# A change to a kernel

A Trainium2 kernel in Tile. Each change is traced through the code before it is run; then its result is given, and at the end why.

## The inputs

The reference program's inputs, by name, type and shape:

~~~text
x: float32 [64, 1024, 14, 14]
L0_conv_w1: float32 [256, 1024, 1, 1]
L0_conv_b1: float32 [256]
L0_conv_g1: float32 [256]
L0_conv_be1: float32 [256]
L0_conv_w2: float32 [256, 256, 3, 3]
L0_conv_b2: float32 [256]
L0_conv_g2: float32 [256]
L0_conv_be2: float32 [256]
L0_conv_w3: float32 [1024, 256, 1, 1]
L0_conv_b3: float32 [1024]
L0_conv_g3: float32 [1024]
L0_conv_be3: float32 [1024]
L0_conv_residual_scale: float32 [1]
L1_conv_w1: float32 [256, 1024, 1, 1]
L1_conv_b1: float32 [256]
L1_conv_g1: float32 [256]
L1_conv_be1: float32 [256]
L1_conv_w2: float32 [256, 256, 3, 3]
L1_conv_b2: float32 [256]
L1_conv_g2: float32 [256]
L1_conv_be2: float32 [256]
L1_conv_w3: float32 [1024, 256, 1, 1]
L1_conv_b3: float32 [1024]
L1_conv_g3: float32 [1024]
L1_conv_be3: float32 [1024]
L1_conv_residual_scale: float32 [1]
~~~

## The kernel

This version passes the check below.

~~~python
import itertools
from contextlib import ExitStack
from functools import partial
import concourse.bass as bass
import concourse.tile as tile
from concourse import masks, mybir
from concourse._compat import with_exitstack
FP = mybir.dt.float32
AF = mybir.ActivationFunctionType
ALU = mybir.AluOpType
P = 128
N, C, H, W = 64, 1024, 14, 14
HW = H * W
M = 256
CS = C // P
MS = M // P
G = 2
T = N // G
PX = G * HW
WH = W // 2
EPS = 1e-5
NPX = N * HW
CH = 2
NT = NPX // (CH * P)
NZT = 4
LAG = 14
GI = 8
NG = N // GI
GPX = GI * HW
RT, NF = 4, 6
LINE = GI * W
BUFS = dict(u=3, t=3, r=4, sums=4, diffs=2, v=2, ms=3, f=2)
PARTS = 5
FOUR = 3, 4
NKS = [4 if i in FOUR else 5 for i in range(NF)]
NK = max(NKS)
D0, D1D2, D3, D1, D2 = range(5)
D0M2, SUM, DIFF, D3M1 = range(4)
B1, G1, BE1, B2, G2, BE2 = (MS * i for i in range(6))
B3, G3, BE3 = (6 * MS + CS * i for i in range(3))
RS = 6 * MS + 3 * CS
NPAR = RS + 1
NROW = M
@with_exitstack
def bottlenecks(ctx: ExitStack, tc: tile.TileContext, x, w1s, w2s, w3s, pars, out):
    nc = tc.nc
    keep = ctx.enter_context(tc.tile_pool(name="keep", bufs=1))
    small = ctx.enter_context(tc.tile_pool(name="small", bufs=2))
    dram = ctx.enter_context(tc.tile_pool(name="dram", bufs=1, space=bass.MemoryType.DRAM))
    y_all = keep.tile([P, MS, NPX], FP, tag="y", name="y")
    y_grp = y_all.rearrange("p s (g h l) -> p s g h l", g=NG, h=H)
    mids = [dram.tile([P, CS * PX], FP, tag=f"mid{t}", name=f"mid{t}") for t in range(T)]
    us = [
        [dram.tile([P, MS, MS, NKS[i], P], FP, tag=f"u{b}_{i}", name=f"u{b}_{i}") for i in range(NF)]
        for b in range(2)
    ]
    def two(t, s):
        j = t % (GI // G)
        return y_grp[:, s, t // (GI // G), :, j * G * W : (j + 1) * G * W]
    class Psum:
        def __init__(self, scope, cycle, **bufs):
            self.pool = scope.enter_context(tc.tile_pool(name="psum", bufs=1, space=bass.MemoryType.PSUM))
            self.cycle, self.bufs = itertools.cycle(cycle), bufs
        def tile(self, n=PX, tag=None):
            tag = tag or next(self.cycle)
            return self.pool.tile([P, 512], FP, tag=tag, name=tag, bufs=self.bufs.get(tag, 1))[:, :n]
    def load_x(pool, b, t, parts=1):
        xt = pool.tile([P, CS, PX], FP, tag="x", name=f"x_{b}_{t}")
        n = CS // parts
        for i in range(parts):
            nc.sync.dma_start(
                out=xt[:, i * n : (i + 1) * n, :].rearrange("p s f -> p (s f)"),
                in_=(x[t] if b == 0 else mids[t])[:, i * n * PX : (i + 1) * n * PX],
            )
        return xt
    def load_w1(pool, b):
        w = pool.tile([P, MS, 2, CS // 2, P], FP, tag="w1", name=f"w1_{b}")
        for h in range(2):
            for o in range(MS):
                nc.scalar.dma_start(out=w[:, o, h], in_=w1s[b][:, o, h])
        return w
    def combine(pool, name, a):
        s = [pool.tile(a[0][0].shape, FP, tag=f"{name}s{i}", name=f"{name}s{i}") for i in range(4)]
        tc.keep_in_program_order(nc.vector.tensor_add(s[0], a[1][0], a[1][1]))
        nc.vector.tensor_sub(s[1], s[0], a[0][0])
        tc.keep_in_program_order(nc.vector.tensor_sub(s[2], a[0][0], a[1][0]))
        nc.vector.tensor_sub(s[3], a[0][1], s[1])
        return a, s
    def combine_w1(pool, w):
        return combine(pool, "w1", [[w[:, o, h] for h in range(2)] for o in range(MS)])
    def combine_w3(pool, w):
        n = CS // 2
        return combine(pool, "w3", [[w[:, s, o * n : (o + 1) * n] for s in range(MS)] for o in range(2)])
    def load_w3(pool, b):
        w = pool.tile([P, MS, CS, P], FP, tag="w3", name=f"w3_{b}")
        nc.sync.dma_start(out=w, in_=w3s[b])
        return w
    def matmul(*args, **kw):
        tc.keep_in_program_order(nc.tensor.matmul(*args, **kw))
    def filters(b, s, o, spare):
        first, second = spare
        w = 3 * P
        g = first[:, : 3 * w].rearrange("p (r m) -> p r m", r=3)
        even, quad = first[:, 3 * w : 4 * w], first[:, 4 * w : 5 * w]
        nc.sync.dma_start(out=g, in_=w2s[b][:, s, o])
        tc.keep_in_program_order(nc.vector.tensor_add(even, g[:, 0], g[:, 2]))
        nc.scalar.activation(even, even, AF.Copy, scale=-1.0 / 6)
        tc.keep_in_program_order(
            nc.vector.scalar_tensor_tensor(quad, g[:, 2], 4.0, g[:, 0], ALU.mult, ALU.add)
        )
        nc.scalar.activation(quad, quad, AF.Copy, scale=1.0 / 24)
        n = NK * P
        rest = first[:, 5 * w + n :]
        bases = {1: (even, -1.0 / 6), 2: (even, 1.0 / 6), 3: (quad, 1.0 / 12), 4: (quad, -1.0 / 12)}
        for i in range(NF):
            u = second[:, (i - 1) * n :] if i in bases else first[:, 3 * w :][:, (2 * w if i == 0 else 0) :]
            u = u[:, : NKS[i] * P].rearrange("p (k m) -> p k m", k=NKS[i])
            row, by = g[:, 0 if i == 0 else 2], 0.25 if i == 0 else 1.0
            if i in bases:
                base, by = bases[i]
                row = rest[:, :w] if i in FOUR else u[:, 0:3, :].rearrange("p k m -> p (k m)")
                nc.vector.scalar_tensor_tensor(row, g[:, 1], by, base, ALU.mult, ALU.add)
                by = 1.0
            if i in FOUR:
                r0, r1, r2 = (row[:, k * P : (k + 1) * P] for k in range(3))
                ends = rest[:, w : w + P]
                nc.vector.tensor_add(ends, r0, r2)
                nc.vector.tensor_add(u[:, SUM], ends, r1)
                nc.vector.tensor_sub(u[:, DIFF], ends, r1)
                nc.scalar.activation(u[:, SUM : DIFF + 1], u[:, SUM : DIFF + 1], AF.Copy, scale=0.5 * by)
                nc.scalar.activation(u[:, D0M2], r0, AF.Copy, scale=-by)
                nc.scalar.activation(u[:, D3M1], r2, AF.Copy, scale=by)
            else:
                if i not in bases:
                    nc.scalar.activation(u[:, 0:3, :].rearrange("p k m -> p (k m)"), row, AF.Copy, scale=by)
                nc.vector.tensor_sub(
                    u[:, D1 : D2 + 1], u[:, D0 : D3 + 1 : D3 - D0], u[:, D1D2 : D1D2 + 1].to_broadcast([P, 2, P])
                )
            nc.gpsimd.dma_start(out=us[b][i][:, s, o], in_=u)
    class Seven:
        def bank(self, tag):
            return self.psum.tile(self.n, self.prefix + tag)
        def p1(self):
            self.y = self.bank("y")
            yield from self.product(self.y, self.a[0][0], self.b[0][0], True)
            self.after1()
        def p2(self):
            self.x = self.bank("x")
            yield from self.product(self.x, self.a[0][1], self.b[1][0], True)
            self.after2()
        def p3(self):
            yield from self.product(self.p, self.s[3], self.b[1][1], False)
            self.after3()
        def p4(self):
            yield from self.product(self.y, self.a[1][1], self.t4, False)
            self.after4()
        def p5(self):
            self.p = self.bank("p")
            yield from self.product(self.p, self.s[0], self.t1, True)
            self.after5()
        def p6(self):
            yield from self.product(self.y, self.s[1], self.t2, False)
            self.after6()
        def p7(self):
            yield from self.product(self.y, self.s[2], self.t3, False)
            self.after7()
    def stream(items):
        before = None
        for now in items:
            yield from now.p1()
            if before is not None:
                yield from before.p3()
                yield from before.p4()
            yield from now.p6()
            if before is not None:
                before.end()
            yield from now.p2()
            yield from now.p5()
            yield from now.p7()
            before = now
        yield from before.p3()
        yield from before.p4()
        before.end()
    def act(*args, **kw):
        tc.keep_in_program_order(nc.scalar.activation(*args, **kw))
    class Conv1(Seven):
        prefix = "a"
        def __init__(self, psum, pool, xs, ts, w1, par, stats):
            self.psum, self.pool, self.ts, self.par, self.stats = psum, pool, ts, par, stats
            self.a, self.s = w1
            self.n = n = len(xs) * PX // 2
            px = [slice(0, n)] * 2 if len(xs) == 2 else [slice(0, n), slice(n, 2 * n)]
            self.b = [
                [xt[:, h * CS // 2 : (h + 1) * CS // 2, p] for xt, p in zip((xs[0], xs[-1]), px)] for h in range(2)
            ]
        def sum(self, i):
            return self.pool.tile([P, CS // 2, self.n], FP, tag=f"at{i}", name=f"at{i}")
        def product(self, bank, w, b, start):
            n = CS // 2
            for i in range(n):
                matmul(bank, w[:, i, :], b[:, i, :], start=start and i == 0, stop=i == n - 1, skip_group_check=True)
                yield
        def saved(self, tag):
            v = self.pool.tile([P, self.n], FP, tag=tag, name=tag)
            act(v, self.y, AF.Copy)
            return v
        def end(self):
            if self.ts[-1] == T - 1 - len(self.ts):
                summarize(self.stats, T // 2 - 1, T - len(self.ts), PX)
        def result(self, o, i, bank, more=None):
            bias = self.par[:, B1 + o : B1 + o + 1]
            if len(self.ts) == 2:
                y = whole = two(self.ts[i], o)
            else:
                whole = two(self.ts[0], o)
                y = whole[:, i * H // 2 : (i + 1) * H // 2]
            ps, more = (v and v.rearrange("p (h l) -> p h l", l=G * W) for v in (bank, more))
            if more is None:
                act(y, ps, AF.Identity, bias=bias)
            else:
                nc.vector.scalar_tensor_tensor(y, ps, bias, more, ALU.add, ALU.add)
            if len(self.ts) == 2 or o != i:
                nc.vector.bn_stats(self.stats[:, o, self.ts[i % len(self.ts)], :], whole)
        def after1(self):
            self.u1 = self.saved("au1")
            self.t1, self.t2, self.t3 = (self.sum(i) for i in range(1, 4))
            nc.vector.tensor_sub(self.t3, self.b[1][1], self.b[0][1])
            nc.vector.tensor_add(self.t2, self.t3, self.b[0][0])
            nc.vector.tensor_sub(self.t1, self.b[0][1], self.b[0][0])
        def after2(self):
            self.result(0, 0, self.x, self.u1)
        def after3(self):
            self.result(0, 1, self.p, self.u2)
        def after4(self):
            self.result(1, 0, self.y)
        def after5(self):
            pass
        def after6(self):
            self.u2 = self.saved("au2")
            self.t4 = self.sum(4)
            nc.vector.tensor_sub(self.t4, self.b[1][0], self.t2)
        def after7(self):
            self.result(1, 1, self.p, self.saved("au3"))
    class Conv3(Seven):
        prefix = "c"
        def __init__(self, psum, pool, xt, q, ys, sums, w3, aff, to):
            self.psum, self.pool, self.xt, self.n = psum, pool, xt, PX // 2
            self.o, self.to = (q, q + CS // 2), to
            (a, s), (self.scale, self.shift) = w3, aff
            self.a, self.s = [[w[:, q] for w in row] for row in a], [w[:, q] for w in s]
            self.b, (self.t1, self.t2, self.t3, self.t4) = ys, sums
            self.u12 = pool.tile([P, PX], FP, tag="cu12", name="cu12", bufs=2)
        def product(self, bank, w, b, start):
            matmul(
                bank.rearrange("p (h l) -> p h l", l=G * W), w, b, start=start, stop=True, skip_group_check=True
            )
            yield
        def saved(self, v, row):
            o = self.o[row]
            act(v, self.y, AF.Identity, scale=self.scale[:, o : o + 1])
            return v
        def part(self, row, i):
            return self.xt[:, self.o[row], i * self.n : (i + 1) * self.n]
        def add(self, row, i, bank):
            o, v = self.o[row], self.part(row, i)
            nc.vector.scalar_tensor_tensor(v, bank, self.scale[:, o : o + 1], v, ALU.mult, ALU.add)
        def relu(self, row):
            o = self.o[row]
            v = self.xt[:, o, :]
            act(v, v, AF.Relu, bias=self.shift[:, o : o + 1])
        def after1(self):
            self.saved(self.u12[:, : self.n], 0)
        def after6(self):
            self.saved(self.u12[:, self.n :], 0)
        def after2(self):
            self.add(0, 0, self.x)
        def after5(self):
            self.add(1, 1, self.p)
        def after7(self):
            u3 = self.saved(self.pool.tile([P, self.n], FP, tag="cu3", name="cu3", bufs=2), 1)
            nc.gpsimd.tensor_add(self.part(1, 1), self.part(1, 1), u3)
        def after3(self):
            self.add(0, 1, self.p)
            v = self.xt[:, self.o[0], :]
            nc.gpsimd.tensor_add(v, v, self.u12)
        def after4(self):
            self.add(1, 0, self.y)
        def end(self):
            for row in range(2):
                self.relu(row)
            if self.to is not None:
                nc.scalar.dma_start(out=self.to, in_=self.xt.rearrange("p s f -> p (s f)"))
    def plain_conv1(psum, t, xt, a, par, stats):
        banks = [psum.tile() for o in range(MS)]
        for h in range(2):
            for o, ps in enumerate(banks):
                for s in range(CS // 2):
                    matmul(ps, a[o][h][:, s], xt[:, h * CS // 2 + s], start=h + s == 0, stop=h + s == CS // 2)
        for o, ps in enumerate(banks):
            y = two(t, o)
            nc.scalar.activation(
                y, ps.rearrange("p (h l) -> p h l", h=H), AF.Identity, bias=par[:, B1 + o : B1 + o + 1]
            )
            nc.vector.bn_stats(stats[:, o, t, :], y)
    def norm(s, y, aff):
        scale, shift = aff
        nc.scalar.activation(y, y, AF.Relu, bias=shift[:, s : s + 1], scale=scale[:, s : s + 1])
    def norm_vector(s, y, aff):
        scale, shift = aff
        nc.vector.tensor_scalar(y, y, scale[:, s : s + 1], shift[:, s : s + 1], ALU.mult, ALU.add)
        nc.vector.tensor_scalar(y, y, 0.0, None, ALU.max)
    def conv2(psum, pool, b, par, aff, stats):
        pairs = [(g, p) for g in range(NG) for p in ((1, 2), (3, 4), (NF - 1, 0))]
        full = RT - 1
        moments = small.tile([P, MS, 2, NG - 2], FP, tag="moments", name="moments")
        center = small.tile([P, MS], FP, tag="center", name="center")
        first_stats = pool.tile([P, MS, PARTS, nc.vector.BN_STATS_DIM], FP, tag="first_stats", name="first_stats")
        idle = pool.tile([P, GPX], FP, tag="idle", name="idle")
        def rows(g, s, k, first, end):
            return y_grp[:, s, g, 4 * first + k - 1 : 4 * end + k - 4 : 4, :]
        def new(tag):
            return pool.tile([P, MS, RT, LINE], FP, tag=tag, name=tag, bufs=BUFS.get(tag, 1))
        def last(to, g, k, by, s=slice(0, MS)):
            nc.scalar.activation(to[:, s, RT - 1, :], y_grp[:, s, g, 4 * (RT - 1) + k - 1, :], AF.Copy, scale=by)
        def stt(to, a, by, c):
            nc.vector.scalar_tensor_tensor(to, a, by, c, ALU.mult, ALU.add)
        def combine(g, pair, between=None):
            ra, rb = new("r"), new("r")
            made = []
            def ready(i, r):
                lines = (full if i in (3, 4) else RT) * GI
                r = r.rearrange("p s r (i w) -> p s (r i) w", i=GI)[:, :, :lines]
                def half(tag):
                    v = pool.tile([P, MS, RT * GI, WH], FP, tag=tag, name=tag, bufs=BUFS[tag])
                    return v[:, :, :lines]
                sums, diffs = half("sums"), None
                nc.vector.tensor_add(sums, r[:, :, :, WH:], r[:, :, :, :WH])
                if i in FOUR:
                    diffs = half("diffs")
                    nc.vector.tensor_sub(diffs, r[:, :, :, :WH], r[:, :, :, WH:])
                    v = pool.tile([P, MS, RT * GI, W], FP, tag="v", name="v", bufs=BUFS["v"])[:, :, :lines]
                    for s in range(MS):
                        q = r[:, s].rearrange("p l (q c) -> p l q c", q=2)
                        nc.vector.tensor_sub(
                            v[:, s, :, 1 : W - 1].rearrange("p l (q c) -> p l q c", q=2),
                            q[:, :, :, 1:], q[:, :, :, : WH - 1],
                        )
                    nc.scalar.activation(v[:, :, :, 0], r[:, :, :, 0], AF.Copy)
                    nc.scalar.activation(v[:, :, :, W - 1], r[:, :, :, W - 1], AF.Copy, scale=-1.0)
                    r = v
                u = pool.tile([P, MS * MS * NK * P], FP, tag="u", name="u", bufs=BUFS["u"])
                u = u[:, : MS * MS * NKS[i] * P].rearrange("p (s o k m) -> p s o k m", s=MS, o=MS, m=P)
                nc.sync.dma_start(out=u, in_=us[b][i])
                made.append((i, lines, r, sums, diffs, u))
            both = slice(0, MS)
            if pair[0] == 1:
                t1, t2 = new("t"), new("t")
                slots = [both] if between is None else [slice(s, s + 1) for s in range(MS)]
                for part in slots:
                    if part.start:
                        between()
                    last(t1, g, 2, -3.0, part)
                    last(t2, g, 1, -3.0, part)
                    for s in range(part.start, part.stop):
                        stt(t1[:, s, :full], rows(g, s, 2, 0, full), -4.0, rows(g, s, 4, 0, full))
                        stt(t2[:, s, :full], rows(g, s, 1, 0, full), -4.0, rows(g, s, 3, 0, full))
                    nc.vector.tensor_add(ra[:, part], t1[:, part], t2[:, part])
                ready(1, ra)
                nc.vector.tensor_sub(rb, t1, t2)
                ready(2, rb)
            elif pair[0] == 3:
                t3, t4 = (new("t")[:, :, :full] for i in range(2))
                for t, k in ((t3, 4), (t4, 3)):
                    ins = nc.vector.tensor_sub(t, rows(g, both, k, 0, full), rows(g, both, k - 2, 0, full))
                    if g == 0:
                        tc.keep_in_program_order(ins)
                stt(ra[:, :, :full], t4, 2.0, t3)
                ready(3, ra)
                stt(rb[:, :, :full], t4, -2.0, t3)
                ready(4, rb)
            else:
                last(ra, g, 2, -4.0)
                last(rb, g, 1, -1.0)
                for s in range(MS):
                    stt(rb[:, s, :full], rows(g, s, 3, 0, full), -5.0, rows(g, s, 5, 0, full))
                    stt(ra[:, s, :full], rows(g, s, 2, 0, full), -5.0, rows(g, s, 4, 0, full))
                for s in range(MS):
                    stt(rb[:, s, :full], rows(g, s, 1, 0, full), 4.0, rb[:, s, :full])
                ready(NF - 1, rb)
                for s in range(MS):
                    stt(ra[:, s, 1:], rows(g, s, 0, 1, RT), 4.0, ra[:, s, 1:])
                ready(0, ra)
            return made
        def products(made, first):
            done = []
            for i, lines, r, sums, diffs, u in made:
                n = lines * WH
                four = i in FOUR
                def bank():
                    return psum.tile(2 * RT * GI * WH).rearrange("p (o n) -> p o n", o=MS)
                less = bank() if four else None
                m = bank()
                eos = [bank() for o in range(MS)]
                def shared(to, k, v, o, s):
                    nc.tensor.matmul(
                        to[:, o, :n], u[:, s, o, k], v[:, s].rearrange("p l c -> p (l c)"),
                        start=(s == 0), stop=(s == MS - 1),
                    )
                def columns(o, s, part):
                    odd, even = (eos[o][:, q, :n].rearrange("p (l c) -> p l c", c=WH) for q in range(2))
                    if four:
                        to, k, v = ((odd, D3M1, r[:, s, :, WH:]), (even, D0M2, r[:, s, :, :WH]))[part]
                        nc.tensor.matmul(to, u[:, s, o, k], v, start=(s == 0), stop=(s == MS - 1))
                        return
                    to, k, v = (
                        (odd, D1, r[:, s, :, WH:]),
                        (odd[:, :, : WH - 1], D3, r[:, s, :, WH + 1 :]),
                        (even, D2, r[:, s, :, :WH]),
                        (even[:, :, 1:], D0, r[:, s, :, : WH - 1]),
                    )[part]
                    start = s == 0 and part % 2 == 0
                    stop = s == MS - 1 and part % 2 == 1
                    if by_slot:
                        start, stop = s + part == 0, s == MS - 1 and part == 3
                    nc.tensor.matmul(to, u[:, s, o, k], v, start=start, stop=stop, skip_group_check=by_slot)
                by_slot = first and not done
                each = list(itertools.product(range(MS), range(MS)))
                if four:
                    for to, k, v in ((less, DIFF, diffs), (m, SUM, sums)):
                        for o, s in each:
                            shared(to, k, v, o, s)
                    for o in range(MS):
                        for part in range(2):
                            for s in range(MS):
                                columns(o, s, part)
                elif by_slot:
                    for s, o in each:
                        for part in range(4):
                            columns(o, s, part)
                    for o, s in each:
                        shared(m, D1D2, sums, o, s)
                else:
                    for o in range(MS):
                        for s in range(MS):
                            shared(m, D1D2, sums, o, s)
                        for part in range(4):
                            for s in range(MS):
                                columns(o, s, part)
                ms = pool.tile([P, MS, RT * GI * WH], FP, tag="ms", name="ms", bufs=BUFS["ms"])
                if i == 1:
                    for o in range(MS):
                        nc.scalar.activation(
                            ms[:, o, :n], m[:, o, :n], AF.Identity, bias=par[:, B2 + o : B2 + o + 1]
                        )
                else:
                    nc.scalar.activation(ms[:, :, :n], (less if four else m)[:, :, :n], AF.Copy)
                done.append((four, lines, m, ms, eos))
            return done
        def halves(f, lines):
            return f.rearrange("p o r (i q c) -> p o q (r i) c", i=GI, q=2)[:, :, :, :lines]
        def shared_part(item, f):
            four, lines, m, ms, eos = item
            if four:
                a, l = (v[:, :, : lines * WH].rearrange("p o (l c) -> p o l c", c=WH) for v in (m, ms))
                for q, op in enumerate((ALU.subtract, ALU.add)):
                    nc.vector.tensor_tensor(halves(f, lines)[:, :, q], a, l, op)
        def column(item, f, o):
            four, lines, m, ms, eos = item
            n = lines * WH
            to = more = halves(f, lines)[:, o]
            if not four:
                more = ms[:, o, None, :n].to_broadcast([P, 2, n]).rearrange("p q (l c) -> p q l c", c=WH)
            nc.vector.tensor_tensor(to, eos[o][:, :, :n].rearrange("p q (l c) -> p q l c", c=WH), more, ALU.add)
        def finish(g, pair, done, acc):
            fa, fb = new("f"), new("f")
            out_rows = [y_grp[:, :, g, k::4, :] for k in range(4)]
            to = {0: first_stats, NG - 1: stats[:, :, 1:]}.get(g)
            def stat(o, k, lines):
                if to is not None:
                    nc.vector.bn_stats(to[:, o, k, :], lines[:, o])
            if pair[0] in (1, 3):
                for item, f in zip(done, (fa, fb)):
                    shared_part(item, f)
                    for o in range(MS):
                        column(item, f, o)
            if pair[0] == 1:
                acc = new("fa"), new("fb")
                nc.vector.tensor_add(acc[0], fa, fb)
                nc.vector.tensor_sub(acc[1], fa, fb)
            elif pair[0] == 3:
                a, d = (v[:, :, :full] for v in acc)
                fa, fb = (v[:, :, :full] for v in (fa, fb))
                c, e = (new(tag)[:, :, :full] for tag in ("fc", "fd"))
                nc.vector.tensor_add(c, fa, fb)
                nc.vector.tensor_sub(e, fa, fb)
                for o in range(MS):
                    stt(out_rows[1][:, o, :full], e[:, o], 2.0, d[:, o])
                    stt(out_rows[2][:, o], c[:, o], 4.0, a[:, o])
                nc.vector.tensor_add(a, a, c)
                stt(d, e, 8.0, d)
                for o in range(MS):
                    stat(o, 1, out_rows[1][:, :, :full])
                    stat(o, 2, out_rows[2])
            else:
                a, d = acc
                end = y_grp[:, :, g, H - 1]
                shared_part(done[0], fa)
                for o in range(MS):
                    column(done[0], fa, o)
                    nc.vector.tensor_add(out_rows[3][:, o], d[:, o, :full], fa[:, o, :full])
                    stat(o, 3, out_rows[3])
                nc.vector.tensor_add(end, d[:, :, full], fa[:, :, full])
                for o in range(MS):
                    stat(o, 4, end)
                if g == NG - 1:
                    merge()
                for o in range(MS):
                    column(done[1], fb, o)
                    nc.vector.tensor_add(out_rows[0][:, o], a[:, o], fb[:, o])
                    stat(o, 0, out_rows[0])
                if g == 0:
                    begin()
            return acc
        def entry(half, count, mean, var):
            to = stats[:, :, 0, 3 * half : 3 * half + 3]
            nc.vector.memset(to[:, :, 0], float(count))
            nc.vector.tensor_copy(to[:, :, 1], mean)
            nc.vector.tensor_scalar(to[:, :, 2], var, float(count), None, ALU.mult)
        def begin():
            mv = small.tile([P, MS, nc.vector.BN_AGGR_DIM], FP, tag="mv_first", name="mv_first")
            for o in range(MS):
                nc.vector.bn_aggr(mv[:, o, :], first_stats[:, o].rearrange("p t f -> p (t f)"))
            nc.vector.tensor_scalar(center, mv[:, :, 0], -1.0, None, ALU.mult)
            entry(0, GPX, mv[:, :, 0], mv[:, :, 1])
        def moment(g, o, k):
            nc.scalar.activation(
                idle, y_all[:, o, g * GPX : (g + 1) * GPX], (AF.Identity, AF.Square)[k], bias=center[:, o : o + 1],
                accum_out=moments[:, o, k, g - 1 : g],
            )
        def merge():
            n = GPX * (NG - 2)
            m = small.tile([P, MS, 2], FP, tag="m12", name="m12")
            for o in range(MS):
                nc.vector.tensor_reduce(m[:, o], moments[:, o], mybir.AxisListType.X, ALU.add)
            nc.vector.tensor_scalar(m, m, 1.0 / n, None, ALU.mult)
            var = small.tile([P, MS], FP, tag="m12var", name="m12var")
            nc.vector.tensor_mul(var, m[:, :, 0], m[:, :, 0])
            nc.vector.tensor_sub(var, m[:, :, 1], var)
            nc.vector.tensor_sub(m[:, :, 0], m[:, :, 0], center)
            entry(1, n, m[:, :, 0], var)
        half = 8
        norm(0, y_grp[:, 0, 0], aff)
        norm_vector(1, y_grp[:, 1, 0, :half], aff)
        ahead = combine(*pairs[0], lambda: norm(1, y_grp[:, 1, 0, half:], aff))
        acc = None
        for k, (g, pair) in enumerate(pairs):
            if pair[0] == 1 and g + 1 < NG:
                for s in range(MS):
                    norm(s, y_grp[:, s, g + 1], aff)
            now, ahead = ahead, combine(*pairs[k + 1]) if k + 1 < len(pairs) else None
            acc = finish(g, pair, products(now, k == 0), acc)
            if g > 1 and pair[0] in (1, 3):
                for i in range(2):
                    moment(g - 1, (1, 3).index(pair[0]), i)
    def conv3(psum, t, o, w3):
        ps = psum.tile()
        for s in range(MS):
            matmul(
                ps.rearrange("p (h l) -> p h l", h=H), w3[:, s, o, :], two(t, s), start=(s == 0), stop=(s == MS - 1)
            )
        return ps
    def gram(psum, pool, aff, crow, beside):
        g0, g1 = psum.tile(M + 1, "cp"), psum.tile(P + 1, "ap")
        zts = [pool.tile([P, CH, M + 1], FP, tag=f"zt{i}", name=f"zt{i}") for i in range(NZT)]
        for zt in zts:
            nc.gpsimd.memset(zt[:, :, M:], 1.0)
        normed = 0
        def products(k, zt):
            for c in range(CH):
                first, last = k == 0 and c == 0, k == NT - 1 and c == CH - 1
                nc.tensor.matmul(g0, zt[:, c, 0:P], zt[:, c, :], start=first, stop=last)
                nc.tensor.matmul(g1, zt[:, c, P:M], zt[:, c, P:], start=first, stop=last)
        before = None
        for k in range(NT):
            while normed < NG and normed * GPX < (k + 3) * CH * P:
                px = [normed * GPX, (normed + 1) * GPX]
                if normed == 0:
                    px.insert(1, CH * P)
                for a, b in zip(px, px[1:]):
                    for s in range(MS):
                        norm(s, y_all[:, s, a:b], aff)
                normed += 1
            tp = psum.tile(CH * M)
            for c in range(CH):
                px = slice((k * CH + c) * P, (k * CH + c + 1) * P)
                for s in range(MS):
                    nc.tensor.transpose(tp[:, (c * MS + s) * P : (c * MS + s + 1) * P], y_all[:, s, px], ident)
            zt = zts[k % NZT]
            nc.vector.tensor_tensor(
                zt[:, :, :M], tp.rearrange("p (c m) -> p c m", c=CH),
                crow[:, None, :].to_broadcast([P, CH, M]), ALU.subtract,
            )
            if before is not None:
                products(*before)
            if k in beside:
                beside[k]()
            before = k, zt
        products(*before)
        return g0, g1
    def conv3_stats(psum, one, pool, grams, w3, ccol, mv):
        g0p, g1p = grams
        g0 = one.tile([P, M + 1], FP, tag="g0", name="g0")
        g1 = one.tile([P, P + 1], FP, tag="g1", name="g1")
        off = one.tile([P, P], FP, tag="goff", name="goff")
        nc.vector.tensor_scalar(g0, g0p, 1.0 / NPX, None, ALU.mult)
        nc.scalar.activation(g1, g1p, AF.Copy, scale=1.0 / NPX)
        nc.vector.tensor_scalar(off, g0[:, P:M], 2.0, None, ALU.mult)
        m = one.tile([P, MS, 2], FP, tag="zmean", name="zmean")
        for s, d in ((0, g0[:, M:]), (1, g1[:, P:])):
            nc.vector.tensor_copy(m[:, s, 1:2], d)
            nc.vector.tensor_add(m[:, s, 0:1], d, ccol[:, s : s + 1])
        quad = psum.tile(3 * CS, "ax").rearrange("p (o k) -> p o k", k=3)
        ones = one.tile([P, 1], FP, tag="ones", name="ones")
        nc.vector.memset(ones, 1.0)
        half = CS // 2
        q = pool.tile([P, MS, C], FP, tag="x", name="q")
        for h in range(2):
            cols = slice(h * half, (h + 1) * half)
            t0, t1 = psum.tile(half * P), psum.tile(half * P)
            matmul(t0, g0[:, 0:P], w3[:, 0, cols, :], start=True, stop=True)
            matmul(t1, off, w3[:, 0, cols, :], start=True, stop=False)
            matmul(t1, g1[:, 0:P], w3[:, 1, cols, :], start=False, stop=True)
            qs = [q[:, s, h * half * P : (h + 1) * half * P] for s in range(MS)]
            for s, t in ((0, t0), (1, t1)):
                nc.vector.tensor_mul(qs[s], t, w3[:, s, cols, :].rearrange("p o c -> p (o c)"))
            nc.vector.tensor_add(qs[0], qs[0], qs[1])
        for o in range(CS):
            for s in range(MS):
                matmul(quad[:, o, 0:2], w3[:, s, o, :], m[:, s, :], start=(s == 0), stop=(s == MS - 1))
        for o in range(CS):
            matmul(quad[:, o, 2:3], q[:, 0, o * P : (o + 1) * P], ones, start=True, stop=True)
        r = small.tile([P, CS, 3], FP, tag="quad", name="quad")
        nc.vector.tensor_copy(r, quad)
        nc.vector.tensor_copy(mv[:, :, 0], r[:, :, 0])
        sq = small.tile([P, CS], FP, tag="sq", name="sq")
        nc.vector.tensor_mul(sq, r[:, :, 1], r[:, :, 1])
        nc.vector.tensor_sub(mv[:, :, 1], r[:, :, 2], sq)
    def residual(psum, pool, b, t, w3, aff, made=()):
        scale, shift = aff
        xt = load_x(pool, b, t)
        to = mids[t] if b == 0 else out[t]
        step = 2 if b == 1 and t == T - 1 else CS
        for o in range(CS):
            ps = made[o] if o < len(made) else conv3(psum, t, o, w3)
            v = xt[:, o, :]
            nc.vector.scalar_tensor_tensor(v, ps, scale[:, o : o + 1], v, ALU.mult, ALU.add)
            nc.scalar.activation(v, v, AF.Relu, bias=shift[:, o : o + 1])
            if (o + 1) % step == 0:
                queue = nc.gpsimd if step == CS else nc.sync
                queue.dma_start(
                    out=to[:, (o + 1 - step) * PX : (o + 1) * PX],
                    in_=xt[:, o + 1 - step : o + 1, :].rearrange("p s f -> p (s f)"),
                )
        return xt
    def fused(psum, pool, xpool, first, w1, w3, aff, par, stats):
        xs = [first, load_x(xpool, 0, 1)]
        def last_convs():
            for t in range(1, T):
                if t + 1 < T:
                    xs.append(load_x(xpool, 0, t + 1))
                ys = [[two(t, s)[:, i * H // 2 : (i + 1) * H // 2] for i in range(2)] for s in range(MS)]
                sums = []
                for i in range(4):
                    v = pool.tile([P, PX // 2], FP, tag=f"ct{i}", name=f"ct{i}", bufs=2 if i > 1 else 1)
                    sums.append(v.rearrange("p (h l) -> p h l", l=G * W))
                t1, t2, t3, t4 = sums
                nc.vector.tensor_sub(t3, ys[1][1], ys[0][1])
                nc.vector.tensor_add(t2, t3, ys[0][0])
                nc.vector.tensor_sub(t1, ys[0][1], ys[0][0])
                nc.vector.tensor_sub(t4, ys[1][0], t2)
                for q in range(CS // 2):
                    yield Conv3(psum, pool, xs[t], q, ys, sums, w3, aff, mids[t] if q == CS // 2 - 1 else None)
        def first_convs():
            for t in range(T):
                yield Conv1(psum, pool, xs[t : t + 1], (t,), w1, par, stats)
        a, c = stream(first_convs()), stream(last_convs())
        for i in range(LAG):
            next(c)
        while True:
            more = next(a, "end"), next(c, "end")
            if more == ("end", "end"):
                break
    def stats_tile(n, name):
        return keep.tile([P, n, T, nc.vector.BN_STATS_DIM], FP, tag=f"stats{n}", name=name)
    def summarize(stats, half, end, count):
        n = stats.shape[1]
        mv = small.tile([P, n, 2, nc.vector.BN_AGGR_DIM], FP, tag=f"part{n}", name="part")
        bounds = 0, half, end
        for o in range(n):
            for h in range(2):
                nc.vector.bn_aggr(
                    mv[:, o, h, :], stats[:, o, bounds[h] : bounds[h + 1], :].rearrange("p t f -> p (t f)")
                )
        for h in range(2):
            to, c = stats[:, :, end - 1, 3 * h : 3 * h + 3], float(count * (bounds[h + 1] - bounds[h]))
            nc.vector.memset(to[:, :, 0:1], c)
            nc.vector.tensor_copy(to[:, :, 1:2], mv[:, :, h, 0:1])
            nc.vector.tensor_scalar(to[:, :, 2:3], mv[:, :, h, 1:2], c, None, ALU.mult)
    def aggregate(stats, first):
        n = stats.shape[1]
        mv = small.tile([P, n, nc.vector.BN_AGGR_DIM], FP, tag=f"mv{n}", name="mv")
        for o in range(n):
            nc.vector.bn_aggr(mv[:, o, :], stats[:, o, first:, :].rearrange("p t f -> p (t f)"))
        return mv
    def affine(mv, n, par, g, be, conv_bias=None):
        def tl(name):
            return small.tile([P, n], FP, tag=f"{name}{n}", name=name)
        v, sd, r, q = tl("v"), tl("sd"), tl("r"), tl("q")
        nc.scalar.activation(sd, mv[:, :, 1], AF.Sqrt, bias=eps)
        nc.vector.tensor_scalar(v, mv[:, :, 1], EPS, None, ALU.add)
        nc.vector.reciprocal(r, sd)
        nc.vector.tensor_mul(q, r, v)
        nc.vector.scalar_tensor_tensor(q, q, -0.5, r, ALU.mult, ALU.mult)
        nc.vector.scalar_tensor_tensor(r, q, 1.5, r, ALU.add, ALU.mult)
        scale, shift = tl("scale"), tl("shift")
        nc.vector.tensor_mul(scale, r, par[:, g : g + n])
        if conv_bias is None:
            off = mv[:, :, 0]
        else:
            off = tl("off")
            bias = par[:, conv_bias : conv_bias + n]
            nc.vector.tensor_add(off, mv[:, :, 0], bias)
            nc.vector.tensor_sub(off, off, bias)
        nc.vector.scalar_tensor_tensor(shift, off, -1.0, scale, ALU.mult, ALU.mult)
        nc.vector.tensor_add(shift, shift, par[:, be : be + n])
        return scale, shift
    def softplus(par):
        a = par[:, RS : RS + 1]
        def tl(name):
            return small.tile([P, 1], FP, tag=name, name=name)
        u, w, l, d, z = tl("u"), tl("w"), tl("l"), tl("d"), tl("z")
        nc.vector.tensor_scalar(u, a, -1.0, None, ALU.mult)
        nc.vector.tensor_tensor(u, u, a, ALU.min)
        nc.scalar.activation(u, u, AF.Exp)
        nc.vector.tensor_scalar(w, u, 1.0, None, ALU.add)
        nc.scalar.activation(l, w, AF.Ln)
        nc.vector.tensor_scalar(d, w, 1.0, None, ALU.subtract)
        nc.vector.tensor_scalar(z, d, 0.0, None, ALU.is_equal)
        nc.vector.tensor_add(d, d, z)
        nc.vector.reciprocal(d, d)
        nc.vector.tensor_mul(l, l, d)
        nc.vector.tensor_add(l, l, z)
        nc.vector.tensor_mul(l, l, u)
        sp = tl("sp")
        nc.vector.tensor_scalar(sp, a, 0.0, None, ALU.max)
        nc.vector.tensor_add(sp, sp, l)
        return sp
    ident = keep.tile([P, P], FP, tag="ident", name="ident")
    eps = keep.tile([P, 1], FP, tag="eps", name="eps")
    nc.vector.memset(eps, EPS)
    par = []
    stats1 = stats_tile(MS, "stats1_0")
    with tc.tile_pool(name="first", bufs=1) as one, tc.tile_pool(
        name="first_x", bufs=4
    ) as xpool, ExitStack() as scope:
        psum = Psum(scope, ["ps"], ps=4, ay=2)
        w1 = load_w1(one, 0)
        pair = [load_x(xpool, 0, t, 4 if t == 0 else 2) for t in range(2)]
        for b in range(2):
            p = keep.tile([P, NPAR], FP, tag=f"par{b}", name=f"par{b}")
            nc.scalar.dma_start(out=p, in_=pars[b][:, :NPAR])
            par.append(p)
        masks.make_identity(nc, ident)
        w1 = combine_w1(one, w1)
        for t, xt in enumerate(pair):
            plain_conv1(psum, t, xt, w1[0], par[0], stats1)
        def items():
            for t in range(2, T, 2):
                xs = [load_x(xpool, 0, t + i) for i in range(2)]
                yield Conv1(psum, one, xs, (t, t + 1), w1, par[0], stats1)
                if t % 4 == 2 and t // 4 < MS * MS:
                    piece = t // 4
                    spare = y_all[:, piece % MS, NPX // 2 :].rearrange("p (i f) -> i p f", i=2)
                    filters(0, piece // MS, piece % MS, spare)
        for _ in stream(items()):
            pass
    for b in range(2):
        pb = par[b]
        sp = softplus(pb)
        ccol = keep.tile([P, MS], FP, tag="ccol", name="ccol")
        nc.vector.tensor_scalar(ccol, pb[:, BE2 : BE2 + MS], 0.0, None, ALU.max)
        aff = affine(aggregate(stats1, T - 3 + b), MS, pb, G1, BE1)
        stats2 = keep.tile([P, MS, 1 + PARTS, nc.vector.BN_STATS_DIM], FP, tag="stats2", name=f"stats2_{b}")
        with tc.tile_pool(name=f"conv2_{b}", bufs=1) as pool, ExitStack() as scope:
            conv2(Psum(scope, ["ps"], ps=8), pool, b, pb, aff, stats2)
        with tc.tile_pool(name=f"last_{b}", bufs=1) as one, tc.tile_pool(
            name=f"last_x_{b}", bufs=4 if b == 0 else 5
        ) as xpool:
            w3 = load_w3(one, b)
            if b == 0:
                w1 = load_w1(one, b + 1)
            aff = affine(aggregate(stats2, 0), MS, pb, G2, BE2)
            with ExitStack() as scope:
                if b == 0:
                    psum = Psum(scope, ["cy", "ay", "cx", "cy", "ay"], cy=2, ay=2)
                else:
                    psum = Psum(scope, ["ps"], ps=5)
                with tc.tile_pool(name=f"gram_{b}", bufs=1) as pool:
                    crow = pool.tile([P, M], FP, tag="crow", name="crow")
                    nc.sync.dma_start(out=crow, in_=pars[b][:, NPAR:])
                    tc.keep_in_program_order(nc.vector.tensor_scalar(crow, crow, 0.0, None, ALU.max))
                    def piece(s, o):
                        spare = [xpool.tile([P, CS * PX], FP, tag="x", name="spare") for i in range(2)]
                        filters(1, s, o, spare)
                    weights = []
                    beside = {}
                    if b == 0:
                        beside = {2 + 12 * i: partial(piece, i // MS, i % MS) for i in range(MS * MS)}
                        beside[NT - 5] = lambda: weights.extend((combine_w1(one, w1), combine_w3(one, w3)))
                    grams = gram(psum, pool, aff, crow, beside)
                    made = [conv3(psum, 0, o, w3) for o in range(2)]
                    mv3 = small.tile([P, CS, nc.vector.BN_AGGR_DIM], FP, tag="mv3", name="mv3")
                    conv3_stats(psum, pool, xpool, grams, w3, ccol, mv3)
                aff = affine(mv3, CS, pb, G3, BE3, conv_bias=B3)
                for a in aff:
                    nc.vector.tensor_scalar(a, a, sp, None, ALU.mult)
                first = residual(psum, xpool, b, 0, w3, aff, made)
                if b == 1:
                    for t in range(1, T):
                        residual(psum, xpool, b, t, w3, aff)
                    return
                stats1 = stats_tile(MS, f"stats1_{b + 1}")
                with tc.tile_pool(name=f"conv1_{b + 1}", bufs=1) as pool:
                    fused(psum, pool, xpool, first, *weights, aff, par[b + 1], stats1)
def kernel(**inputs):
    import numpy as np
    import concourse.bacc as bacc
    from concourse.bass_utils import run_bass_kernel_spmd
    def packed(b):
        def get(name):
            return np.asarray(inputs[f"L{b}_conv_{name}"])
        cols = [get(n).reshape(P, MS) for n in ("b1", "g1", "be1", "b2", "g2", "be2")]
        cols += [get(n).reshape(P, CS) for n in ("b3", "g3", "be3")]
        cols.append(np.broadcast_to(get("residual_scale").reshape(1, 1), (P, 1)))
        cols.append(np.broadcast_to(get("be2").reshape(P, MS).T.reshape(1, M), (P, M)))
        w1 = get("w1").reshape(P, MS, P, CS).transpose(2, 3, 1, 0)
        w1 = w1.reshape(P, 2, CS // 2, MS, P).transpose(0, 3, 1, 2, 4)
        w2 = get("w2").reshape(P, MS, P, MS, 3, 3).transpose(2, 3, 4, 5, 1, 0)
        w2 = w2.transpose(0, 1, 4, 2, 3, 5).reshape(P, MS, MS, 3, 3 * P)
        w3 = get("w3").reshape(P, CS, P, MS).transpose(2, 3, 1, 0)
        return {f"w1_{b}": w1, f"w2_{b}": w2, f"w3_{b}": w3, f"par_{b}": np.concatenate(cols, axis=1)}
    x = np.asarray(inputs["x"]).reshape(T, G, P, CS, H, WH, 2)[..., ::-1].transpose(0, 2, 3, 4, 1, 6, 5)
    arrays = {"x": x.reshape(T, P, CS * PX), **packed(0), **packed(1)}
    arrays = {f"in_{k}": np.ascontiguousarray(v) for k, v in arrays.items()}
    nc = bacc.Bacc("TRN2", target_bir_lowering=False, num_devices=1)
    aps = {
        k: nc.dram_tensor(k, v.shape, mybir.dt.from_np(v.dtype), kind="ExternalInput").ap()
        for k, v in arrays.items()
    }
    out = nc.dram_tensor("out", (T, P, CS * PX), FP, kind="ExternalOutput").ap()
    with tile.TileContext(nc) as tc:
        bottlenecks(
            tc, aps["in_x"], *([aps[f"in_{w}_{b}"] for b in range(2)] for w in ("w1", "w2", "w3", "par")), out
        )
    r = run_bass_kernel_spmd(nc, [arrays], core_ids=[0])
    y = r.results[0]["out"].reshape(T, P, CS, H, G, 2, WH).transpose(0, 4, 1, 2, 3, 6, 5)[..., ::-1]
    return np.ascontiguousarray(y.reshape(N, C, H, W))
~~~

## The check

Each version is built for the chip and then run in the instruction-level simulator with its race detector on. The run must end, and the outputs must be finite and agree with the reference within bounds. A version can fail by a data race, a semaphore race, a deadlock, NaN or inf, wrong values, a read of memory that it has not written, or a refusal by the build. The simulator fills memory that was never written with NaN and refuses most reads of bytes that still belong to an earlier tile. Tile gives a tile its slot at its first write; tiles of one tag take their slots in the order in which the code first writes them, while other ready work may be reordered; a deadlock over slots is found when the kernel is built.

## Change 1, to the kernel above

~~~diff
--- before.py
+++ after.py
@@ -20,9 +20,11 @@
 WH = W // 2
 EPS = 1e-5
 NPX = N * HW
-CH = 2
-NT = NPX // (CH * P)
-NZT = 4
+CH0, CH = 7, 7
+QPX = (NPX - CH0 * P) // 4
+SPX = CH * P // 4
+NT = QPX // SPX
+NZT = 2
 LAG = 14
 GI = 8
 NG = N // GI
@@ -79,8 +81,11 @@
             for o in range(MS):
                 nc.scalar.dma_start(out=w[:, o, h], in_=w1s[b][:, o, h])
         return w
+    def sums_tile(pool, name):
+        return pool.tile([P, 4 * CS // 2 * P], FP, tag=f"{name}s", name=f"{name}s")
     def combine(pool, name, a):
-        s = [pool.tile(a[0][0].shape, FP, tag=f"{name}s{i}", name=f"{name}s{i}") for i in range(4)]
+        s = sums_tile(pool, name).rearrange("p (i s m) -> p i s m", i=4, m=P)
+        s = [s[:, i] for i in range(4)]
         tc.keep_in_program_order(nc.vector.tensor_add(s[0], a[1][0], a[1][1]))
         nc.vector.tensor_sub(s[1], s[0], a[0][0])
         tc.keep_in_program_order(nc.vector.tensor_sub(s[2], a[0][0], a[1][0]))
@@ -569,43 +574,59 @@
                 ps.rearrange("p (h l) -> p h l", h=H), w3[:, s, o, :], two(t, s), start=(s == 0), stop=(s == MS - 1)
             )
         return ps
-    def gram(psum, pool, aff, crow, beside):
+    def gram(psum, pool, homes, aff, crow, beside):
         g0, g1 = psum.tile(M + 1, "cp"), psum.tile(P + 1, "ap")
         zts = [pool.tile([P, CH, M + 1], FP, tag=f"zt{i}", name=f"zt{i}") for i in range(NZT)]
         for zt in zts:
             nc.gpsimd.memset(zt[:, :, M:], 1.0)
-        normed = 0
-        def products(k, zt):
-            for c in range(CH):
-                first, last = k == 0 and c == 0, k == NT - 1 and c == CH - 1
-                nc.tensor.matmul(g0, zt[:, c, 0:P], zt[:, c, :], start=first, stop=last)
-                nc.tensor.matmul(g1, zt[:, c, P:M], zt[:, c, P:], start=first, stop=last)
-        before = None
+        runs = y_all[:, :, CH0 * P :].rearrange("p s (i f) -> p s i f", i=4)
+        def products(zt, c, first, last):
+            nc.tensor.matmul(g0, zt[:, c, 0:P], zt[:, c, :], start=first, stop=last)
+            nc.tensor.matmul(g1, zt[:, c, P:M], zt[:, c, P:], start=first, stop=last)
+        def spread(k):
+            px = slice(k * SPX, (k + 1) * SPX)
+            for s in range(MS):
+                norm(s, runs[:, s, :, px], aff)
+            to = sums_tile(homes, ("w1", "w3")[k % 2])[:, : MS * 4 * SPX]
+            to = to.rearrange("p (s j f) -> p s j f", s=MS, j=4)
+            for i in range(4):
+                for j in range(4):
+                    nc.sync.dma_start(
+                        out=to[32 * i : 32 * i + 32, :, j, :], in_=runs[32 * j : 32 * j + 32, :, i, px]
+                    )
+            return to
+        def transposed(k, zd):
+            zt = zts[k % NZT]
+            nc.vector.transpose(
+                zt[:, :, :M].rearrange("p b (a c) -> p b a c", c=32),
+                zd.rearrange("p s j (b r) -> p b (s j) r", r=32),
+            )
+            nc.vector.tensor_sub(zt[:, :, :M], zt[:, :, :M], crow[:, None, :].to_broadcast([P, CH, M]))
+            return zt
+        for a, b in ((0, 2 * P), (2 * P, CH0 * P)):
+            for s in range(MS):
+                norm(s, y_all[:, s, a:b], aff)
+        moved = [spread(k) for k in range(2)]
+        zt = zts[-1]
+        for c in range(CH0):
+            tp = psum.tile(M)
+            for s in range(MS):
+                nc.tensor.transpose(tp[:, s * P : (s + 1) * P], y_all[:, s, c * P : (c + 1) * P], ident)
+            nc.vector.tensor_tensor(zt[:, c, :M], tp, crow, ALU.subtract)
+            if c > 0:
+                products(zt, c - 1, c == 1, False)
+        ready = transposed(0, moved.pop(0))
+        products(zt, CH0 - 1, False, False)
         for k in range(NT):
-            while normed < NG and normed * GPX < (k + 3) * CH * P:
-                px = [normed * GPX, (normed + 1) * GPX]
-                if normed == 0:
-                    px.insert(1, CH * P)
-                for a, b in zip(px, px[1:]):
-                    for s in range(MS):
-                        norm(s, y_all[:, s, a:b], aff)
-                normed += 1
-            tp = psum.tile(CH * M)
-            for c in range(CH):
-                px = slice((k * CH + c) * P, (k * CH + c + 1) * P)
-                for s in range(MS):
-                    nc.tensor.transpose(tp[:, (c * MS + s) * P : (c * MS + s + 1) * P], y_all[:, s, px], ident)
-            zt = zts[k % NZT]
-            nc.vector.tensor_tensor(
-                zt[:, :, :M], tp.rearrange("p (c m) -> p c m", c=CH),
-                crow[:, None, :].to_broadcast([P, CH, M]), ALU.subtract,
-            )
-            if before is not None:
-                products(*before)
             if k in beside:
                 beside[k]()
-            before = k, zt
-        products(*before)
+            zt = ready
+            if k + 1 < NT:
+                ready = transposed(k + 1, moved.pop(0))
+                if k + 2 < NT:
+                    moved.append(spread(k + 2))
+            for c in range(CH):
+                products(zt, c, False, k == NT - 1 and c == CH - 1)
         return g0, g1
     def conv3_stats(psum, one, pool, grams, w3, ccol, mv):
         g0p, g1p = grams
@@ -815,9 +836,9 @@
                     weights = []
                     beside = {}
                     if b == 0:
-                        beside = {2 + 12 * i: partial(piece, i // MS, i % MS) for i in range(MS * MS)}
-                        beside[NT - 5] = lambda: weights.extend((combine_w1(one, w1), combine_w3(one, w3)))
-                    grams = gram(psum, pool, aff, crow, beside)
+                        beside = {1 + 3 * i: partial(piece, i // MS, i % MS) for i in range(MS * MS)}
+                        beside[NT - 1] = lambda: weights.extend((combine_w1(one, w1), combine_w3(one, w3)))
+                    grams = gram(psum, pool, one, aff, crow, beside)
                     made = [conv3(psum, 0, o, w3) for o in range(2)]
                     mv3 = small.tile([P, CS, nc.vector.BN_AGGR_DIM], FP, tag="mv3", name="mv3")
                     conv3_stats(psum, pool, xpool, grams, w3, ccol, mv3)
~~~

### Trace

1. The hunks, in order.
- Constants: `CH0, CH = 7, 7`, `QPX`, `SPX`, `NT`, `NZT = 2`.
- `sums_tile` and `combine`: four tiles `{name}s0..3` become one tile, tag `w1s` or `w3s`, cut into four slices.
- `gram`: takes a pool `homes`. The first 896 pixels use TensorE transposes into `psum.tile(M)`. The rest use partition-moving DMAs into `w1s`/`w3s` tiles, then `nc.vector.transpose` into `zts`.
- `gram` loop: 13 trips with one tile made ahead. Automatic PSUM tiles are now drawn only by the 7 leading chunks.
- Call site: `beside` keys become 1, 4, 7, 10 and `NT - 1`, and `one` is passed as `homes`.

2. Constants. NPX = 12544 and CH0 * P = 896. QPX = 11648 / 4 = 2912, SPX = 896 / 4 = 224, NT = 13. Pixels covered: 896 + 4 * 13 * 224 = 12544, so every pixel is counted once and `1.0 / NPX` still fits.

3. `combine` shapes. `sums_tile` holds 4 * 8 // 2 * 128 = 2048 floats. With i=4 and m=128 the rearrange gives s=4, so each slice is [P, 4, 128]. That equals the `w[:, o, h]` shape and the `w[:, s, o * n : (o + 1) * n]` shape. The uses `w[:, i, :]` and `w[:, q]` stay valid. Closed.

4. Do the DMAs and the vector transpose give the right matrix? The DMA writes to[32i+r, s, j, f] = runs[32j+r, s, i, f]. Both sides are [32, 2, 224], and only dim 0 walks partitions. The transpose input is `p b (s j) r`. The strides are j = 224 and s = 896, so (s j) merges, and the view is [128, 7, 8, 32]. The output is [128, 7, 8, 32] with b stride 257. A 32×32 block stays inside one quadrant: zt[32i+r, b, 32(4s+j)+c] = channel (s, 32j+c) at pixel 32b+r of run i. The column is 128s + 32j + c, the same order as the PE path and `crow`. The Trainium skill describes the VectorE transpose as 32×32 blocks from SBUF to SBUF. It does not settle fp32 legality for this view, so a small doubt remains there. The pixel order within the sum is immaterial.

5. Is anything read before it is written? `zts[-1]` is zt1: the leading chunks write columns :M of c = 0..6, and the memset writes column M. `transposed(0)` writes zts[0]. At k=0 `transposed(1)` rewrites zts[1] after all seven leading products were traced. At k=11 `transposed(12)` goes into zts[0], last read at k=10. Normed ranges: 0:256, 256:896, and each `spread(k)` norms its own four runs first. The last products use c=6 with `first` False, which is right: `c == 1` opened both groups and k=12, c=6 closes them. `g0` and `g1` are in separate banks. Closed.

6. Slots of `w1s` and `w3s`, one buffer each. `spread(0)` takes w1s and `spread(1)` takes w3s. `spread(2)` comes at k=0 after `transposed(1)`, and its predecessor spread(0) was read by `transposed(0)`. In a middle trip, k=5, spread(7) takes w3s, whose holder spread(5) was read at k=4. At k=12 `combine_w1` takes w1s, whose holder spread(12) was read by `transposed(12)` at k=11. w3s was last held by spread(11), read at k=10. No cycle here.

7. SBUF. For b=0: y 100352, x 4 * 12544 = 50176, `one` 4 * 8192 = 32768; together 183296. The gram pool is 2 * 7196 + 1024 + 1028 + 516 + 512 plus trifles, about 17.5 KB. The later conv1_1 pool on the same base is 12544 + 2352 + 4704 + 4704 = 24304 and is unchanged, so gram stays below a peak that already fitted. For b=1: 100352 + 62720 + 8192 + 16384 = 187648, plus 17.5 KB = about 205.2 KB, below the 207600 of that b=0 phase. Space closes.

8. PSUM for b=0: `Psum(scope, ["cy", "ay", "cx", "cy", "ay"], cy=2, ay=2)`. The banks are cy 2, ay 2, cx 1, cp, ap, ax = 8. Each `tile()` without a tag advances `next(self.cycle)`, so the number of draws in `gram` fixes the tags of everything after it. `bufs.get("cx", 1)` gives one slot.

9. Draws before the change: 12544 / 256 = 49 tiles, and 49 mod 5 = 4. The two `made` tiles were ay and cy. The four t tiles were ay, cx, cy, ay. With ay=2, the last ay needed only the first t0 to be released, and its `tensor_mul` does that. With cy=2, the t0 of h=1 had the second cy slot. No t tile waited for a `made` tile.

10. Draws after the change: 7 tiles, cy, ay, cx, cy, ay, cy, ay. The filters in `piece` draw none, and `quad`, `g0` and `g1` name their tags. The next position is 7 mod 5 = 2:
- `made[0]` = cx, `made[1]` = cy.
- h=0: `t0` = ay, `t1` = cy (second cy slot).
- h=1: `t0` = ay, `t1` = cx.
Can the last `t1` get the only cx slot?

11. `made[0]` was written first, by `conv3(psum, 0, o, w3)`, whose matmuls are kept in program order before those of `conv3_stats`. Its only reader is `ps = made[o] if o < len(made)` followed by `scalar_tensor_tensor(v, ps, scale[:, o : o + 1], ...)` in `residual`. `scale` comes from `affine(mv3, ...)`. `mv3` is filled from `quad`, whose column 2 is a matmul over `q[:, 0, ...]`. For h=1 that q is built from `tensor_mul(qs[s], t, ...)` with t the cx tile. Thus the matmul into `t1` waits for the release of made[0], made[0] waits for scale, and scale waits for that matmul. The cycle closes on data dependencies and one slot, so reordering of ready work cannot break it.

12. Remaining places. For b=1 the tag `ps` has five slots: made 2 plus t tiles, at most 4 more, with h=0's t0 freed by its multiply. That is fine. `beside` pieces at k = 1, 4, 7, 10 each take two x tiles of four, and the combine at k=12 fills `weights` before `fused`. Both are in order.

13. The vector transpose into a strided `zt` is the riskiest new operand, and nothing printed rejects it. The certain fault is the phase of the PSUM tag cycle: 7 draws in place of 49 hand the single cx bank to `made[0]` and then ask for it again in `conv3_stats` before made[0] can be read. The build should report a deadlock over slots while scheduling b=0, before any value is computed.

Verdict before the run: it deadlocks (chance of passing: 3 in 100).

### Result

The version deadlocked.

~~~text
DeadlockException: Deadlock detected!
Tile cx_4104 (needed by I-4106, InstMatmult from kernel.py::104) is waiting for a slot of tag 'cx' (without tag= or offset=, a tile's tag is its name) of pool 'psum' (bufs=1); all of that tag's slots are held by cx_4073.
Tile x_0_3_4329 (needed by I-4330, InstDMACopy from kernel.py::73) is waiting for a slot of tag 'x' of pool 'last_x_0' (bufs=4); all of that tag's slots are held by q_4094, x_0_0_4162, x_0_1_4203, x_0_2_4205.
If the tiles on a line above must be live at the same time, raise bufs= for their tag or give some of them another tag.
  line 882, in kernel: with tile.TileContext(nc) as tc:
~~~

## Trying a fix

Steps 10 and 11 found this: cx_4073 is `made[0]`, and cx_4104, needed by I-4106, is the last `t1`. The line for x_0_3_4329 follows, since q_4094 waits behind I-4106. The repair must rotate the tag list so that seven draws end where 49 did.

~~~diff
--- before.py
+++ after.py
@@ -824,5 +824,5 @@
             with ExitStack() as scope:
                 if b == 0:
-                    psum = Psum(scope, ["cy", "ay", "cx", "cy", "ay"], cy=2, ay=2)
+                    psum = Psum(scope, ["cx", "cy", "ay", "cy", "ay"], cy=2, ay=2)
                 else:
                     psum = Psum(scope, ["ps"], ps=5)
~~~

Seven draws now leave position 2: `made` gets ay and cy, and the four t tiles get ay, cx, cy, ay, as before the change. Only the last ay waits, for the first `t0`, which its multiply frees. The leading chunks reuse cx once, after a plain read. Bank totals stay at eight, and b=1 is untouched. The risk left is the fp32 vector transpose and the partition-moving DMAs, whose values no run has yet tested. Chance of passing: 85 in 100.

The patched version passed the check.

It was not run on a chip. The patch cures the fault: it rotates the tag list and gives up no part of the change. The rotation is one repair and not the only one: two more draws from the old list before `made` would give the same tags. "Only the last ay waits" holds just between `made` and the t tiles; the earlier ones may also wait for slots of the leading chunks. `CH0` still sets the phase, so a new count of leading chunks must be checked again.

## Why change 1 failed

A tile's reader must not depend on a later tile of the same tag that can get its slot only after that reader has run; for a tag with one slot, every later tile of the tag is such a tile. The rule comes from the message, which names a tag all of whose slots are held, and from `self.bufs.get(tag, 1)`. Before the change the number of draws and the order of the tag list, together with `cy=2, ay=2`, protected these lines: the draws and the order kept the single-slot bank away from both `made` tiles.

On a chip. The build stops while the instructions are being ordered, so no program exists and nothing reaches a chip.

The trace in hindsight. Steps 9 to 11 decided it: 49 mod 5 = 4 and 7 mod 5 = 2 recount correctly, and step 11's chain ends at the pair of tiles that the message prints. The SBUF sums of step 7 also recount: 183296, 24304, 187648 and 207600.

The trace did not foresee the message's second line, which is a consequence of the first. Step 4 left the fp32 legality of `nc.vector.transpose` open; the patched version keeps that instruction and passes, so the build and the simulator accept it. The same pass agrees with the space, slot and indexing closures of steps 2 to 7 and 12, though it tests none of them alone.

To carry over. When a change alters how many tiles a loop draws from a shared cycle of PSUM tags, recount the draws modulo the cycle length and name the tag of every later tile. Check above all that no tile's reader depends on a later tile that must wait for that tile's slot; a tag with one slot leaves the least room.
